# First-half PSUM evacuation moved wholly to the Vector engine, weight-sign preparation split by tap parity, and output stores cut in two

A Trainium2 kernel in raw Bass, reviewed for correctness before it was run.

## The reference

~~~python
import numpy as np
import jax
import jax.numpy as jnp
def _softmax(x, axis=-1):
    return jax.nn.softmax(x, axis=axis)
def _gelu(x):
    return jax.nn.gelu(x, approximate=True)
def _silu(x):
    return jax.nn.silu(x)
def _sigmoid(x):
    return jax.nn.sigmoid(x)
def _layernorm(x, axis=-1, eps=1e-05):
    m = jnp.mean(x, axis=axis, keepdims=True)
    v = jnp.var(x, axis=axis, keepdims=True)
    return (x - m) / jnp.sqrt(v + eps)
def _scatter_add(tgt, idx, src, axis=0):
    return tgt.at[idx].add(src)
def _segment_sum(src, seg, n):
    return jax.ops.segment_sum(src, seg, n)
kernel_name = 'mk_conv_preact_d1_conv_nchw256_r4_00f009'
def setup_inputs(seed: int=0):
    np.random.seed(seed)
    _w = jnp.asarray
    def _rec_inputs():
        import jax
        import jax.numpy as jnp
        _gk = jax.random.key(seed)
        x = -0.0002091 + 1 * jax.random.normal(jax.random.fold_in(_gk, 1), (32, 64, 56, 56), jnp.float32)
        return x
    x = _rec_inputs()
    def _L0_conv_setup():
        import jax, jax.numpy as jnp
        import numpy as np
        BOUND = 1.0
        key = jax.random.key(seed)
        kx, kw = jax.random.split(key)
        x = jax.random.normal(kx, (32, 64, 56, 56), dtype=jnp.float32)
        fan_in = 64 * 3 * 3
        fan_out = 64 * 3 * 3
        std = 2.0 * np.sqrt(2.0 / (fan_in + fan_out))
        W = jax.random.normal(kw, (64, 64, 3, 3), dtype=jnp.float32) * std
        return {'x': x, 'W': W}
    _L0_conv_all = _L0_conv_setup()
    _L0_conv_in = {k: v for k, v in _L0_conv_all.items() if k in ('W',)}
    del _L0_conv_all
    return {'x': x, 'L0_conv_W': _L0_conv_in['W']}
def reference(x, L0_conv_W):
    import jax
    import jax.numpy as jnp
    def _L0_conv_ref(x, W):
        import jax, jax.numpy as jnp
        import numpy as np
        BOUND = 1.0
        cw = jnp.clip(W, -BOUND, BOUND)
        bw = cw + jax.lax.stop_gradient(jnp.sign(W) - cw)
        out = jax.lax.conv_general_dilated(x, bw, window_strides=(1, 1), padding=((1, 1), (1, 1)), dimension_numbers=('NCHW', 'OIHW', 'NCHW'))
        return out
    def _gn(v, G=32, eps=1e-05):
        B_, C_, H_, W_ = v.shape
        g = v.reshape(B_, G, C_ // G, H_, W_)
        m = jnp.mean(g, axis=(2, 3, 4), keepdims=True)
        s = jnp.var(g, axis=(2, 3, 4), keepdims=True)
        return ((g - m) / jnp.sqrt(s + eps)).reshape(v.shape)
    def _ln_c(v, eps=1e-06):
        m = jnp.mean(v, axis=1, keepdims=True)
        s = jnp.var(v, axis=1, keepdims=True)
        return (v - m) / jnp.sqrt(s + eps)
    def _ln_t(v, eps=1e-05):
        m = jnp.mean(v, axis=-1, keepdims=True)
        s = jnp.var(v, axis=-1, keepdims=True)
        return (v - m) / jnp.sqrt(s + eps)
    def _to_tokens(v):
        B_, C_, H_, W_ = v.shape
        return v.reshape(B_, C_, H_ * W_).transpose(0, 2, 1)
    def _from_tokens(t, like):
        B_, C_, H_, W_ = like.shape
        return t.transpose(0, 2, 1).reshape(B_, C_, H_, W_)
    x = x + _L0_conv_ref(_gn(x), L0_conv_W)
    return x
_drawn_inputs = setup_inputs
def setup_inputs(seed=0):
    import zlib
    import numpy as np
    out = dict(_drawn_inputs(seed))
    spreads = {}
    factors = {}
    for name, (base, spread) in spreads.items():
        noise = np.random.default_rng([zlib.crc32(name.encode()), seed]).standard_normal(out[name].shape)
        drawn = base * np.exp(spread * noise) if base else spread * noise
        out[name] = jnp.asarray(drawn.astype(out[name].dtype))
    for name, factor in factors.items():
        out[name] = (out[name] * factor).astype(out[name].dtype)
    return out
~~~

## The kernel before

This version passed the check below.

~~~python
from contextlib import ExitStack
import concourse.bass as bass
from concourse import mybir
F32 = mybir.dt.float32
F16 = mybir.dt.float16
ALU = mybir.AluOpType
ACT = mybir.ActivationFunctionType
GROUPS = 32
EPS = 1e-5
SCALE = 2.0 ** 9
XRING = 8
HRING = 3
NRING = 2
WARM_UP = (14, 5)
def conv_preact_kernel(nc: bass.Bass, x: bass.AP, w: bass.AP, out: bass.AP):
    B, C, H, W = x.shape
    CO, _, KH, KW = w.shape
    assert 2 * C == 128 and CO == C and C // GROUPS == 2 and KH == KW == 3
    assert (C // GROUPS) * H * W * SCALE ** 2 < 65504.0 ** 2
    PAIRS = B // 2
    HW = H * W
    TAPS = KH * KW
    BR = 7
    BN = BR * W
    NB = H // BR
    assert NB == 8 and BN <= 512
    CUTS = [0, 15, 29, 43, 56]
    CHUNKS = list(zip(CUTS[:-1], CUTS[1:]))
    NC = len(CHUNKS)
    SN = 8 * W
    NS = HW // SN
    PARTS = [range(0, 2), range(2, 4), range(4, 6), range(6, NS)]
    PARTS0 = [range(0, 2), range(2, 4), range(4, 5), range(5, 6), range(6, NS)]
    assert PAIRS % XRING == 0 and (PAIRS - 1) % HRING == 0
    HI_OF_FIRST = 3
    x_pairs = x.rearrange("(n b) c h w -> n (b c) (h w)", b=2)
    out_pairs = out.rearrange("(n b) c h w -> n (b c) (h w)", b=2)
    with ExitStack() as ctx:
        def sb(name, shape, dt):
            return ctx.enter_context(nc.sbuf_tensor(name, shape, dt))
        def sem(name):
            return ctx.enter_context(nc.semaphore(name))
        xbuf = sb("xbuf", [128, XRING, HW], F32)
        xnorm = sb("xnorm", [128, NRING, HW], F32)
        his = sb("his", [128, HRING, HW], F16)
        los = sb("los", [128, HRING, HW], F16)
        moved = sb("moved", [128, 2, BN], F32)
        w_raw = sb("w_raw", [CO, C * TAPS], F32)
        w_sign = sb("w_sign", [CO, C * TAPS], F16)
        blank = sb("blank", [128, BN], F16)
        w_taps = sb("w_taps", [128, TAPS, CO], F16)
        ident = sb("ident", [CO, CO], F16)
        stats = sb("stats", [128, 2, 2 * NS, 6], F32)
        group = sb("group", [128, 2], F32)
        var, std, inv, dev = [sb(name, [128, 1], F32) for name in ("var", "std", "inv", "dev")]
        coef = sb("coef", [128, XRING, 2], F32)
        zero = sb("zero", [128, 1], F32)
        small = sb("small", [128, 1], F32)
        warm = sb("warm", [128, 1], F32)
        psum = ctx.enter_context(nc.psum_tensor("psum", [128, 8, 512], F32))
        x0_loaded = [sem(f"x0_loaded{h}") for h in range(len(PARTS0))]
        loaded = [[sem(f"loaded{s}_{h}") for h in range(len(PARTS))] for s in range(XRING)]
        stored = [[sem(f"stored{s}_{g}") for g in range(2)] for s in range(XRING)]
        last_added = sem("last_added")
        last_stored = sem("last_stored")
        w_loaded = sem("w_loaded")
        w_step = sem("w_step")
        ident_step = sem("ident_step")
        zero_ready = sem("zero_ready")
        blank_ready = sem("blank_ready")
        w_turned = sem("w_turned")
        w_ready = sem("w_ready")
        stats_ready = sem("stats_ready")
        coef_step = sem("coef_step")
        group_ready = sem("group_ready")
        std_ready = sem("std_ready")
        coef_ready = sem("coef_ready")
        xnorm_first = sem("xnorm_first")
        xnorm_ready = sem("xnorm_ready")
        hi_first = sem("hi_first")
        hi_ready = sem("hi_ready")
        lo_ready = sem("lo_ready")
        conv_done = sem("conv_done")
        straight0 = sem("straight0")
        evacuated1 = sem("evacuated1")
        moved_ready = sem("moved_ready")
        added = sem("added")
        LOW, HIGH, ALL = slice(0, 64), slice(64, 128), slice(0, 128)
        def rows(t, a, b):
            return t[:, a * W:b * W].rearrange("p (h w) -> p h w", w=W)
        def xnorm_done(pair, c):
            return c - 1 if pair == 0 else 2 + (pair - 1) * NC + c + 1
        def hi_done(pair, c):
            return c if pair == 0 else HI_OF_FIRST + (pair - 1) * NC + c + 1
        def lo_done(pair, c):
            return pair * NC + c + 1
        def x_blocks(lanes, s, g, odd):
            half = xbuf[lanes, s, g * 4 * BN:(g + 1) * 4 * BN]
            return half.rearrange("p (k o m) -> p k o m", k=2, o=2)[:, :, odd, :]
        def psum_blocks(lanes, g, odd):
            return psum[lanes, 4 * g + 2 * odd:4 * g + 2 * odd + 2, 0:BN]
        def bank_of(n):
            return n // 4 * 4 + n % 2 * 2 + n % 4 // 2
        LAST = [(0, 4), (4, BR)]
        LAST_BANK = {(6, 0): bank_of(6), (7, 0): bank_of(7), (6, 1): 0, (7, 1): 2}
        def last_part(image, lanes, n, part):
            r0, r1 = LAST[part]
            return image[lanes, (n * BR + r0) * W:(n * BR + r1) * W]
        def last_rows(blocks, part):
            r0, r1 = LAST[part]
            return blocks.rearrange("p (n m) -> p n m", n=2)[:, :, r0 * W:r1 * W]
        block = ctx.enter_context(nc.Block())
        @block.sync
        def _(sp):
            for h, pieces in enumerate(PARTS0):
                part = slice(pieces[0] * SN, (pieces[-1] + 1) * SN)
                sp.dma_start(xbuf[:, 0, part], x_pairs[0][:, part]).then_inc(x0_loaded[h], 16)
            sp.dma_start(w_raw[:], w.rearrange("o c h w -> o (c h w)")).then_inc(w_loaded, 16)
            sp.wait_ge(x0_loaded[2], 16)
            def load(pair, h):
                s = pair % XRING
                part = slice(PARTS[h][0] * SN, (PARTS[h][-1] + 1) * SN)
                if pair >= XRING and h == 0:
                    for g in range(2):
                        sp.wait_ge(stored[s][g], 16 * (pair // XRING))
                sp.dma_start(xbuf[:, s, part], x_pairs[pair][:, part]).then_inc(loaded[s][h], 16)
            def load_after(phases):
                pair, h = 2 + (phases + 2) // 4, (phases + 2) % 4
                if pair < PAIRS:
                    sp.wait_ge(conv_done, phases)
                    load(pair, h)
            def store(pair, g):
                s = pair % XRING
                part = slice(g * 4 * BN, (g + 1) * 4 * BN)
                if g == 0:
                    sp.wait_ge(straight0, pair + 1)
                    sp.wait_ge(added, pair + 1)
                else:
                    sp.wait_ge(evacuated1, 3 * (pair + 1))
                sp.dma_start(out_pairs[pair][:, part], xbuf[:, s, part]).then_inc(stored[s][g], 16)
            for h in range(4):
                load(1, h)
            for h in range(3):
                load(2, h)
            for phases in range(1, 4):
                load_after(phases)
            for pair in range(PAIRS - 1):
                load_after(4 * pair + 4)
                store(pair, 0)
                load_after(4 * pair + 5)
                store(pair, 1)
                load_after(4 * pair + 6)
                load_after(4 * pair + 7)
            last = PAIRS - 1
            s = last % XRING
            for k in range(3):
                sp.wait_ge(last_added, 3 * (k + 1))
                part = slice(2 * k * BN, 2 * (k + 1) * BN)
                sp.dma_start(out_pairs[last][:, part], xbuf[:, s, part]).then_inc(last_stored, 16)
            sp.wait_ge(last_added, 12)
            sp.dma_start(last_rows(out_pairs[last][:, 6 * BN:8 * BN], 0),
                         last_rows(xbuf[:, s, 6 * BN:8 * BN], 0)).then_inc(last_stored, 16)
            sp.wait_ge(last_added, 13)
            sp.dma_start(last_part(out_pairs[last], ALL, 6, 1), last_part(xbuf[:, s, :], ALL, 6, 1)).then_inc(last_stored, 16)
            sp.wait_ge(last_added, 15)
            sp.dma_start(last_part(out_pairs[last], ALL, 7, 1), last_part(xbuf[:, s, :], ALL, 7, 1)).then_inc(last_stored, 16)
            for s in range(XRING):
                for g in range(2):
                    sp.wait_ge(stored[s][g], 16 * ((PAIRS - 1 - s + XRING - 1) // XRING))
            sp.wait_ge(last_stored, 6 * 16)
        @block.gpsimd
        def _(pool):
            nc.gpsimd.memset(blank[:], 0.0).then_inc(blank_ready, 1)
            nc.gpsimd.memset(ident[:], 0.0).then_inc(ident_step, 1)
            pool.wait_ge(ident_step, 1)
            nc.gpsimd.affine_select(out=ident[:], in_=ident[:], compare_op=ALU.not_equal, fill=1.0,
                                    base=0, pattern=[[-1, CO]], channel_multiplier=1).then_inc(ident_step, 1)
            def lo(pair, c):
                a, b = CHUNKS[c]
                if pair == 0 and c < 2:
                    pool.wait_ge(xnorm_first, c + 1)
                if pair == 0 and c == 0:
                    pool.wait_ge(hi_first, 1)
                else:
                    pool.wait_ge(hi_ready, hi_done(pair, c))
                nc.gpsimd.tensor_tensor(rows(los[:, pair % HRING, :], a, b), rows(xnorm[:, pair % NRING, :], a, b),
                                        rows(his[:, pair % HRING, :], a, b), ALU.subtract).then_inc(lo_ready, 1)
            def add(pair):
                s = pair % XRING
                pool.wait_ge(moved_ready, 2 * (pair + 1))
                nc.gpsimd.tensor_tensor(x_blocks(ALL, s, 0, 1), moved[:], x_blocks(ALL, s, 0, 1),
                                        ALU.add).then_inc(added, 1)
            for c in range(NC):
                lo(0, c)
            for pair in range(1, PAIRS):
                add(pair - 1)
                lo(pair, 0)
                lo(pair, 1)
                lo(pair, 2)
                lo(pair, 3)
        @block.scalar
        def _(act):
            def deviation(pair):
                act.wait_ge(group_ready, pair + 1)
                nc.scalar.activation(std[:], group[:, 1:2], ACT.Sqrt, bias=small[:],
                                     scale=0.25 / SCALE ** 2).then_inc(std_ready, 1)
            def normalise(pair, c):
                a, b = CHUNKS[c]
                s = pair % XRING
                if pair >= NRING:
                    act.wait_ge(lo_ready, lo_done(pair - NRING, NC - 1))
                nc.scalar.activation(xnorm[:, pair % NRING, a * W:b * W], xbuf[:, s, a * W:b * W], ACT.Identity,
                                     bias=coef[:, s, 1:2], scale=coef[:, s, 0:1]).then_inc(xnorm_ready, 1)
            def hi(pair, c):
                a, b = CHUNKS[c]
                if pair >= HRING:
                    act.wait_ge(conv_done, 4 * (pair - HRING + 1))
                act.wait_ge(xnorm_ready, xnorm_done(pair, c))
                nc.scalar.copy(his[:, pair % HRING, a * W:b * W],
                               xnorm[:, pair % NRING, a * W:b * W]).then_inc(hi_ready, 1)
            def move(pair):
                act.wait_ge(conv_done, 4 * pair + 2)
                if pair >= 1:
                    act.wait_ge(added, pair)
                nc.scalar.mul(moved[LOW], psum_blocks(HIGH, 0, 1), 1.0 / SCALE).then_inc(moved_ready, 1)
                nc.scalar.mul(moved[HIGH], psum_blocks(LOW, 0, 1), 1.0 / SCALE).then_inc(moved_ready, 1)
            act.wait_ge(zero_ready, 2)
            nc.scalar.activation(warm[:], zero[:], ACT.Sqrt, bias=zero[:])
            act.wait_ge(w_loaded, 16)
            nc.scalar.activation(w_sign[:], w_raw[:], ACT.Sign, bias=zero[LOW]).then_inc(w_step, 1)
            deviation(0)
            act.wait_ge(w_turned, 1)
            nc.scalar.copy(w_taps[:, 0:8, :], psum[:, 0, :].rearrange("p (t o) -> p t o", o=CO)).then_inc(w_ready, 1)
            nc.scalar.copy(w_taps[:, 8, :], psum[:, 1, 0:CO]).then_inc(w_ready, 1)
            act.wait_ge(coef_ready, 2)
            a, b = CHUNKS[1]
            nc.scalar.activation(his[:, 0, a * W:b * W], xbuf[:, 0, a * W:b * W], ACT.Identity,
                                 bias=coef[:, 0, 1:2], scale=coef[:, 0, 0:1]).then_inc(hi_ready, 1)
            normalise(0, 2)
            normalise(0, 3)
            hi(0, 2)
            hi(0, 3)
            move(0)
            deviation(1)
            for pair in range(1, PAIRS):
                if pair > 1:
                    move(pair - 1)
                act.wait_ge(coef_ready, 2 * (pair + 1))
                normalise(pair, 0)
                if pair == 1:
                    hi(pair, 0)
                normalise(pair, 1)
                if pair > 1:
                    hi(pair, 0)
                normalise(pair, 2)
                hi(pair, 1)
                hi(pair, 2)
                normalise(pair, 3)
                if pair + 1 < PAIRS:
                    deviation(pair + 1)
                hi(pair, 3)
        @block.vector
        def _(dve):
            nc.vector.memset(zero[:], 0.0).then_inc(zero_ready, 1)
            nc.vector.memset(small[:], EPS * 0.25 / SCALE ** 2).then_inc(zero_ready, 1)
            STEPS = 4
            def piece_stats(pair, n):
                s = pair % XRING
                for h, pieces in enumerate(PARTS):
                    if pair and n == pieces[0]:
                        dve.wait_ge(loaded[s][h], 16 * (pair // XRING + (s > 0)))
                nc.vector.bn_stats(stats[:, pair % 2, n, :], xbuf[:, s, n * SN:(n + 1) * SN]).then_inc(stats_ready, 1)
            def swap(pair):
                dve.wait_ge(stats_ready, (pair + 1) * NS)
                nc.vector.stream_shuffle(stats[:, pair % 2, NS:2 * NS, :], stats[:, pair % 2, 0:NS, :],
                                         [i ^ 1 for i in range(32)]).then_inc(coef_step, 1)
            def aggregate(pair):
                dve.wait_ge(coef_step, pair * STEPS + 1)
                nc.vector.bn_aggr(group[:], stats[:, pair % 2]).then_inc(group_ready, 1)
            def variance(pair):
                dve.wait_ge(group_ready, pair + 1)
                nc.vector.tensor_scalar(var[:], group[:, 1:2], 0.25 / SCALE ** 2, EPS * 0.25 / SCALE ** 2,
                                        ALU.mult, ALU.add).then_inc(coef_step, 1)
            def inverse(pair):
                dve.wait_ge(std_ready, pair + 1)
                nc.vector.reciprocal(inv[:], std[:]).then_inc(coef_step, 1)
            def newton(pair):
                dve.wait_ge(coef_step, pair * STEPS + 3)
                nc.vector.tensor_scalar(dev[:], var[:], inv[:], std[:], ALU.mult, ALU.add).then_inc(coef_step, 1)
            def scale(pair):
                dve.wait_ge(coef_step, pair * STEPS + 4)
                nc.vector.reciprocal(coef[:, pair % XRING, 0:1], dev[:]).then_inc(coef_ready, 1)
            def bias(pair):
                dve.wait_ge(coef_ready, 2 * pair + 1)
                nc.vector.tensor_scalar(coef[:, pair % XRING, 1:2], group[:, 0:1], coef[:, pair % XRING, 0:1], -1.0,
                                        ALU.mult, ALU.mult).then_inc(coef_ready, 1)
            def normalise_first(c):
                a, b = CHUNKS[c]
                nc.vector.tensor_scalar(xnorm[:, 0, a * W:b * W], xbuf[:, 0, a * W:b * W],
                                        coef[:, 0, 0:1], coef[:, 0, 1:2], ALU.mult, ALU.add).then_inc(xnorm_first, 1)
            def hi_of_first():
                a, b = CHUNKS[0]
                dve.wait_ge(coef_ready, 1)
                nc.vector.tensor_scalar(his[:, 0, a * W:b * W], xbuf[:, 0, a * W:b * W],
                                        group[:, 0:1], coef[:, 0, 0:1], ALU.subtract, ALU.mult).then_inc(hi_first, 1)
            def evacuate(pair, g, lanes, of, odd, done):
                xs = x_blocks(lanes, pair % XRING, g, odd)
                nc.vector.scalar_tensor_tensor(xs, psum_blocks(of, g, odd), 1.0 / SCALE, xs,
                                               ALU.mult, ALU.add).then_inc(done, 1)
            def evacuate0(pair):
                dve.wait_ge(conv_done, 4 * pair + 2)
                evacuate(pair, 0, ALL, ALL, 0, straight0)
            def evacuate1(pair, k):
                dve.wait_ge(conv_done, 4 * pair + 4)
                lanes, of, odd = [(ALL, ALL, 0), (LOW, HIGH, 1), (HIGH, LOW, 1)][k]
                evacuate(pair, 1, lanes, of, odd, evacuated1)
            for h, pieces in enumerate(PARTS0):
                dve.wait_ge(x0_loaded[h], 16)
                for n in pieces:
                    piece_stats(0, n)
            swap(0)
            aggregate(0)
            variance(0)
            inverse(0)
            newton(0)
            scale(0)
            hi_of_first()
            bias(0)
            dve.wait_ge(coef_ready, 2)
            normalise_first(0)
            normalise_first(1)
            for n in range(NS):
                piece_stats(1, n)
            swap(1)
            aggregate(1)
            variance(1)
            inverse(1)
            newton(1)
            scale(1)
            bias(1)
            evacuate0(0)
            for n in range(NS):
                piece_stats(2, n)
            for pair in range(1, PAIRS):
                nxt = pair + 1 < PAIRS
                after = pair + 2 < PAIRS
                if nxt:
                    swap(pair + 1)
                evacuate1(pair - 1, 0)
                if nxt:
                    aggregate(pair + 1)
                evacuate1(pair - 1, 1)
                if nxt:
                    variance(pair + 1)
                evacuate1(pair - 1, 2)
                if after:
                    piece_stats(pair + 2, 0)
                if nxt:
                    inverse(pair + 1)
                if after:
                    piece_stats(pair + 2, 1)
                if nxt:
                    newton(pair + 1)
                    scale(pair + 1)
                    bias(pair + 1)
                if after:
                    for n in range(2, 5):
                        piece_stats(pair + 2, n)
                if pair < PAIRS - 1:
                    evacuate0(pair)
                if after:
                    for n in range(5, NS):
                        piece_stats(pair + 2, n)
            last = PAIRS - 1
            image = xbuf[:, last % XRING, :]
            def evacuate_last(xs, acc):
                nc.vector.scalar_tensor_tensor(xs, acc, 1.0 / SCALE, xs, ALU.mult, ALU.add).then_inc(last_added, 1)
            for k in range(3):
                dve.wait_ge(conv_done, 4 * last + k + 1)
                even, odd = slice(2 * k * BN, (2 * k + 1) * BN), slice((2 * k + 1) * BN, (2 * k + 2) * BN)
                evacuate_last(image[:, even], psum[:, bank_of(2 * k), 0:BN])
                evacuate_last(image[LOW, odd], psum[HIGH, bank_of(2 * k + 1), 0:BN])
                evacuate_last(image[HIGH, odd], psum[LOW, bank_of(2 * k + 1), 0:BN])
            for part in range(2):
                dve.wait_ge(conv_done, 4 * last + 4 + part)
                n = (LAST[part][1] - LAST[part][0]) * W
                evacuate_last(last_part(image, ALL, 6, part), psum[:, LAST_BANK[6, part], 0:n])
                evacuate_last(last_part(image, LOW, 7, part), psum[HIGH, LAST_BANK[7, part], 0:n])
                evacuate_last(last_part(image, HIGH, 7, part), psum[LOW, LAST_BANK[7, part], 0:n])
        @block.tensor
        def _(pe):
            def warm_up(rounds):
                for _ in range(rounds):
                    for lanes, cols, bank in ((LOW, LOW, 4), (HIGH, HIGH, 5), (LOW, HIGH, 6), (HIGH, LOW, 7)):
                        pe.matmul(psum[cols, bank, 0:BN], blank[lanes, 0:CO], blank[lanes, :], start=True, stop=True)
            pe.wait_ge(blank_ready, 1)
            pe.wait_ge(x0_loaded[0], 16)
            warm_up(WARM_UP[0])
            pe.wait_ge(ident_step, 2)
            pe.wait_ge(w_step, 1)
            signs = w_sign[:].rearrange("o (c t) -> o t c", t=TAPS)
            for t in range(TAPS):
                for lanes in (LOW, HIGH):
                    mm = pe.matmul(psum[lanes, t // 8, (t % 8) * CO:(t % 8 + 1) * CO],
                                   signs[:, t, :], ident[:], start=True, stop=True)
            mm.then_inc(w_turned, 1)
            warm_up(WARM_UP[1])
            pe.wait_ge(w_ready, 2)
            ORDER = sorted(range(TAPS), key=lambda t: (abs(t // KW - 1) + abs(t % KW - 1), t))
            def products(slot, half, g, k, t, start, stop):
                dy, dx = t // KW - 1, t % KW - 1
                left, right = max(0, -dx), min(W, W - dx)
                n0 = 4 * g + 2 * k
                for lanes, cols, n in ((LOW, LOW, n0), (HIGH, HIGH, n0), (LOW, HIGH, n0 + 1), (HIGH, LOW, n0 + 1)):
                    a, b = max(n * BR, -dy), min((n + 1) * BR, H - dy)
                    outs = psum[cols, bank_of(n), 0:BN].rearrange("p (h w) -> p h w", w=W)
                    mm = pe.matmul(outs[:, a - n * BR:b - n * BR, left:right], w_taps[lanes, t, :],
                                   rows(half[lanes, slot, :], a + dy, b + dy)[:, :, left + dx:right + dx],
                                   start=start, stop=stop)
                return mm
            def last_products(slot, half, part, t, start, stop):
                dy, dx = t // KW - 1, t % KW - 1
                left, right = max(0, -dx), min(W, W - dx)
                r0, r1 = LAST[part]
                for lanes, cols, n in ((LOW, LOW, 6), (HIGH, HIGH, 6), (LOW, HIGH, 7), (HIGH, LOW, 7)):
                    first = n * BR + r0
                    b = min(n * BR + r1, H - dy)
                    outs = psum[cols, LAST_BANK[n, part], 0:(r1 - r0) * W].rearrange("p (h w) -> p h w", w=W)
                    mm = pe.matmul(outs[:, 0:b - first, left:right], w_taps[lanes, t, :],
                                   rows(half[lanes, slot, :], first + dy, b + dy)[:, :, left + dx:right + dx],
                                   start=start, stop=stop)
                return mm
            def last_phase(slot):
                for part in range(2):
                    for i, t in enumerate(ORDER):
                        last_products(slot, his, part, t, i == 0, False)
                    for i, t in enumerate(reversed(ORDER)):
                        mm = last_products(slot, los, part, t, False, i == TAPS - 1)
                    mm.then_inc(conv_done, 1)
            def phase(slot, g, k):
                for i, t in enumerate(ORDER):
                    products(slot, his, g, k, t, i == 0, False)
            def phase_lo(slot, g, k):
                for i, t in enumerate(reversed(ORDER)):
                    mm = products(slot, los, g, k, t, False, i == TAPS - 1)
                mm.then_inc(conv_done, 1)
            for pair in range(PAIRS):
                slot = pair % HRING
                for g in range(2):
                    if pair == 0 and g == 0:
                        pe.wait_ge(hi_first, 1)
                        phase(slot, 0, 0)
                        pe.wait_ge(hi_ready, hi_done(0, 1))
                        phase(slot, 0, 1)
                        pe.wait_ge(lo_ready, lo_done(0, 0))
                        phase_lo(slot, 0, 0)
                        pe.wait_ge(lo_ready, lo_done(0, 1))
                        phase_lo(slot, 0, 1)
                        continue
                    if pair and g == 0:
                        pe.wait_ge(straight0, pair)
                        pe.wait_ge(moved_ready, 2 * pair)
                    elif pair:
                        pe.wait_ge(evacuated1, 3 * pair)
                    for k in range(2):
                        c = 2 * g + k
                        pe.wait_ge(hi_ready, hi_done(pair, c))
                        if pair == PAIRS - 1 and c == 3:
                            pe.wait_ge(lo_ready, lo_done(pair, c))
                            pe.wait_ge(last_added, 3)
                            last_phase(slot)
                            continue
                        phase(slot, g, k)
                        pe.wait_ge(lo_ready, lo_done(pair, c))
                        phase_lo(slot, g, k)
_INS = ["x", "L0_conv_W"]
def kernel(**inputs):
    import numpy as _np
    import concourse.bacc as _bacc
    from concourse import mybir as _mybir
    from concourse.bass_utils import run_bass_kernel_spmd as _run
    nc = _bacc.Bacc("TRN2", target_bir_lowering=False, num_devices=1)
    arrays, args = {}, []
    for name in _INS:
        a = _np.ascontiguousarray(inputs[name])
        arrays[f"in_{name}_dram"] = a
        args.append(nc.dram_tensor(f"in_{name}_dram", a.shape, _mybir.dt.from_np(a.dtype), kind="ExternalInput").ap())
    shape = tuple(inputs["x"].shape)
    args.append(nc.dram_tensor("out_0_dram", shape, _mybir.dt.float32, kind="ExternalOutput").ap())
    conv_preact_kernel(nc, *args)
    r = _run(nc, [arrays], core_ids=[0])
    return r.results[0]["out_0_dram"]
~~~

## The change

The residual add for the first half of each image pair no longer goes through a ScalarE copy and a GpSimd add. VectorE does it in three fused scale-and-add instructions, as it already does for the second half, which frees ScalarE, GpSimd and the `moved` buffer. The weight signs are laid out tap-first and turned in two batches, five even taps and then four odd taps, so that the first convolution phase can start on the even taps while the odd ones are still being prepared. Stores go out as two DMAs per half, and the early loads of pair 2 are paced by the statistics of pair 1.

~~~diff
--- before.py
+++ after.py
@@ -10,9 +10,9 @@
 SCALE = 2.0 ** 9
 XRING = 8
 HRING = 3
 NRING = 2
-WARM_UP = (14, 5)
+WARM_UP = (14, 6, 1)
 def conv_preact_kernel(nc: bass.Bass, x: bass.AP, w: bass.AP, out: bass.AP):
     B, C, H, W = x.shape
     CO, _, KH, KW = w.shape
     assert 2 * C == 128 and CO == C and C // GROUPS == 2 and KH == KW == 3
@@ -43,11 +43,10 @@
         xbuf = sb("xbuf", [128, XRING, HW], F32)
         xnorm = sb("xnorm", [128, NRING, HW], F32)
         his = sb("his", [128, HRING, HW], F16)
         los = sb("los", [128, HRING, HW], F16)
-        moved = sb("moved", [128, 2, BN], F32)
         w_raw = sb("w_raw", [CO, C * TAPS], F32)
-        w_sign = sb("w_sign", [CO, C * TAPS], F16)
+        w_sign = sb("w_sign", [CO, TAPS, C], F16)
         blank = sb("blank", [128, BN], F16)
         w_taps = sb("w_taps", [128, TAPS, CO], F16)
         ident = sb("ident", [CO, CO], F16)
         stats = sb("stats", [128, 2, 2 * NS, 6], F32)
@@ -80,12 +79,10 @@
         hi_first = sem("hi_first")
         hi_ready = sem("hi_ready")
         lo_ready = sem("lo_ready")
         conv_done = sem("conv_done")
-        straight0 = sem("straight0")
+        evacuated0 = sem("evacuated0")
         evacuated1 = sem("evacuated1")
-        moved_ready = sem("moved_ready")
-        added = sem("added")
         LOW, HIGH, ALL = slice(0, 64), slice(64, 128), slice(0, 128)
         def rows(t, a, b):
             return t[:, a * W:b * W].rearrange("p (h w) -> p h w", w=W)
         def xnorm_done(pair, c):
@@ -121,27 +118,28 @@
                 s = pair % XRING
                 part = slice(PARTS[h][0] * SN, (PARTS[h][-1] + 1) * SN)
                 if pair >= XRING and h == 0:
                     for g in range(2):
-                        sp.wait_ge(stored[s][g], 16 * (pair // XRING))
+                        sp.wait_ge(stored[s][g], 32 * (pair // XRING))
                 sp.dma_start(xbuf[:, s, part], x_pairs[pair][:, part]).then_inc(loaded[s][h], 16)
             def load_after(phases):
                 pair, h = 2 + (phases + 2) // 4, (phases + 2) % 4
                 if pair < PAIRS:
                     sp.wait_ge(conv_done, phases)
                     load(pair, h)
             def store(pair, g):
                 s = pair % XRING
-                part = slice(g * 4 * BN, (g + 1) * 4 * BN)
                 if g == 0:
-                    sp.wait_ge(straight0, pair + 1)
-                    sp.wait_ge(added, pair + 1)
+                    sp.wait_ge(evacuated0, 3 * (pair + 1))
                 else:
                     sp.wait_ge(evacuated1, 3 * (pair + 1))
-                sp.dma_start(out_pairs[pair][:, part], xbuf[:, s, part]).then_inc(stored[s][g], 16)
+                for k in range(2):
+                    part = slice((4 * g + 2 * k) * BN, (4 * g + 2 * k + 2) * BN)
+                    sp.dma_start(out_pairs[pair][:, part], xbuf[:, s, part]).then_inc(stored[s][g], 16)
             for h in range(4):
                 load(1, h)
             for h in range(3):
+                sp.wait_ge(stats_ready, NS + 2 * (h + 1))
                 load(2, h)
             for phases in range(1, 4):
                 load_after(phases)
             for pair in range(PAIRS - 1):
@@ -165,9 +163,9 @@
             sp.wait_ge(last_added, 15)
             sp.dma_start(last_part(out_pairs[last], ALL, 7, 1), last_part(xbuf[:, s, :], ALL, 7, 1)).then_inc(last_stored, 16)
             for s in range(XRING):
                 for g in range(2):
-                    sp.wait_ge(stored[s][g], 16 * ((PAIRS - 1 - s + XRING - 1) // XRING))
+                    sp.wait_ge(stored[s][g], 32 * ((PAIRS - 1 - s + XRING - 1) // XRING))
             sp.wait_ge(last_stored, 6 * 16)
         @block.gpsimd
         def _(pool):
             nc.gpsimd.memset(blank[:], 0.0).then_inc(blank_ready, 1)
@@ -184,17 +182,11 @@
                 else:
                     pool.wait_ge(hi_ready, hi_done(pair, c))
                 nc.gpsimd.tensor_tensor(rows(los[:, pair % HRING, :], a, b), rows(xnorm[:, pair % NRING, :], a, b),
                                         rows(his[:, pair % HRING, :], a, b), ALU.subtract).then_inc(lo_ready, 1)
-            def add(pair):
-                s = pair % XRING
-                pool.wait_ge(moved_ready, 2 * (pair + 1))
-                nc.gpsimd.tensor_tensor(x_blocks(ALL, s, 0, 1), moved[:], x_blocks(ALL, s, 0, 1),
-                                        ALU.add).then_inc(added, 1)
             for c in range(NC):
                 lo(0, c)
             for pair in range(1, PAIRS):
-                add(pair - 1)
                 lo(pair, 0)
                 lo(pair, 1)
                 lo(pair, 2)
                 lo(pair, 3)
@@ -217,35 +209,31 @@
                     act.wait_ge(conv_done, 4 * (pair - HRING + 1))
                 act.wait_ge(xnorm_ready, xnorm_done(pair, c))
                 nc.scalar.copy(his[:, pair % HRING, a * W:b * W],
                                xnorm[:, pair % NRING, a * W:b * W]).then_inc(hi_ready, 1)
-            def move(pair):
-                act.wait_ge(conv_done, 4 * pair + 2)
-                if pair >= 1:
-                    act.wait_ge(added, pair)
-                nc.scalar.mul(moved[LOW], psum_blocks(HIGH, 0, 1), 1.0 / SCALE).then_inc(moved_ready, 1)
-                nc.scalar.mul(moved[HIGH], psum_blocks(LOW, 0, 1), 1.0 / SCALE).then_inc(moved_ready, 1)
             act.wait_ge(zero_ready, 2)
             nc.scalar.activation(warm[:], zero[:], ACT.Sqrt, bias=zero[:])
             act.wait_ge(w_loaded, 16)
-            nc.scalar.activation(w_sign[:], w_raw[:], ACT.Sign, bias=zero[LOW]).then_inc(w_step, 1)
+            raw = w_raw[:].rearrange("o (c t) -> o t c", t=TAPS)
+            nc.scalar.activation(w_sign[:, 0:TAPS:2, :], raw[:, 0:TAPS:2, :], ACT.Sign, bias=zero[LOW]).then_inc(w_step, 1)
             deviation(0)
             act.wait_ge(w_turned, 1)
-            nc.scalar.copy(w_taps[:, 0:8, :], psum[:, 0, :].rearrange("p (t o) -> p t o", o=CO)).then_inc(w_ready, 1)
-            nc.scalar.copy(w_taps[:, 8, :], psum[:, 1, 0:CO]).then_inc(w_ready, 1)
+            nc.scalar.copy(w_taps[:, 0:TAPS:2, :],
+                           psum[:, 0, 0:5 * CO].rearrange("p (t o) -> p t o", o=CO)).then_inc(w_ready, 1)
+            nc.scalar.activation(w_sign[:, 1:TAPS:2, :], raw[:, 1:TAPS:2, :], ACT.Sign, bias=zero[LOW]).then_inc(w_step, 1)
+            act.wait_ge(w_turned, 2)
+            nc.scalar.copy(w_taps[:, 1:TAPS:2, :],
+                           psum[:, 1, 0:4 * CO].rearrange("p (t o) -> p t o", o=CO)).then_inc(w_ready, 1)
             act.wait_ge(coef_ready, 2)
             a, b = CHUNKS[1]
             nc.scalar.activation(his[:, 0, a * W:b * W], xbuf[:, 0, a * W:b * W], ACT.Identity,
                                  bias=coef[:, 0, 1:2], scale=coef[:, 0, 0:1]).then_inc(hi_ready, 1)
             normalise(0, 2)
             normalise(0, 3)
             hi(0, 2)
             hi(0, 3)
-            move(0)
             deviation(1)
             for pair in range(1, PAIRS):
-                if pair > 1:
-                    move(pair - 1)
                 act.wait_ge(coef_ready, 2 * (pair + 1))
                 normalise(pair, 0)
                 if pair == 1:
                     hi(pair, 0)
@@ -306,14 +294,16 @@
             def evacuate(pair, g, lanes, of, odd, done):
                 xs = x_blocks(lanes, pair % XRING, g, odd)
                 nc.vector.scalar_tensor_tensor(xs, psum_blocks(of, g, odd), 1.0 / SCALE, xs,
                                                ALU.mult, ALU.add).then_inc(done, 1)
-            def evacuate0(pair):
+            WHERE = [(ALL, ALL, 0), (LOW, HIGH, 1), (HIGH, LOW, 1)]
+            def evacuate0(pair, k):
                 dve.wait_ge(conv_done, 4 * pair + 2)
-                evacuate(pair, 0, ALL, ALL, 0, straight0)
+                lanes, of, odd = WHERE[k]
+                evacuate(pair, 0, lanes, of, odd, evacuated0)
             def evacuate1(pair, k):
                 dve.wait_ge(conv_done, 4 * pair + 4)
-                lanes, of, odd = [(ALL, ALL, 0), (LOW, HIGH, 1), (HIGH, LOW, 1)][k]
+                lanes, of, odd = WHERE[k]
                 evacuate(pair, 1, lanes, of, odd, evacuated1)
             for h, pieces in enumerate(PARTS0):
                 dve.wait_ge(x0_loaded[h], 16)
                 for n in pieces:
@@ -337,9 +327,10 @@
             inverse(1)
             newton(1)
             scale(1)
             bias(1)
-            evacuate0(0)
+            for k in range(3):
+                evacuate0(0, k)
             for n in range(NS):
                 piece_stats(2, n)
             for pair in range(1, PAIRS):
                 nxt = pair + 1 < PAIRS
@@ -363,14 +354,15 @@
                     newton(pair + 1)
                     scale(pair + 1)
                     bias(pair + 1)
                 if after:
-                    for n in range(2, 5):
+                    for n in range(2, 4):
                         piece_stats(pair + 2, n)
                 if pair < PAIRS - 1:
-                    evacuate0(pair)
+                    for k in range(3):
+                        evacuate0(pair, k)
                 if after:
-                    for n in range(5, NS):
+                    for n in range(4, NS):
                         piece_stats(pair + 2, n)
             last = PAIRS - 1
             image = xbuf[:, last % XRING, :]
             def evacuate_last(xs, acc):
@@ -396,18 +388,18 @@
             pe.wait_ge(blank_ready, 1)
             pe.wait_ge(x0_loaded[0], 16)
             warm_up(WARM_UP[0])
             pe.wait_ge(ident_step, 2)
-            pe.wait_ge(w_step, 1)
-            signs = w_sign[:].rearrange("o (c t) -> o t c", t=TAPS)
-            for t in range(TAPS):
-                for lanes in (LOW, HIGH):
-                    mm = pe.matmul(psum[lanes, t // 8, (t % 8) * CO:(t % 8 + 1) * CO],
-                                   signs[:, t, :], ident[:], start=True, stop=True)
-            mm.then_inc(w_turned, 1)
-            warm_up(WARM_UP[1])
-            pe.wait_ge(w_ready, 2)
-            ORDER = sorted(range(TAPS), key=lambda t: (abs(t // KW - 1) + abs(t % KW - 1), t))
+            for odd in range(2):
+                pe.wait_ge(w_step, odd + 1)
+                for i, t in enumerate(range(odd, TAPS, 2)):
+                    for lanes in (LOW, HIGH):
+                        mm = pe.matmul(psum[lanes, odd, i * CO:(i + 1) * CO], w_sign[:, t, :], ident[:],
+                                       start=True, stop=True)
+                mm.then_inc(w_turned, 1)
+                warm_up(WARM_UP[1 + odd])
+            pe.wait_ge(w_ready, 1)
+            ORDER = [4, 0, 2, 6, 8, 1, 3, 5, 7]
             def products(slot, half, g, k, t, start, stop):
                 dy, dx = t // KW - 1, t % KW - 1
                 left, right = max(0, -dx), min(W, W - dx)
                 n0 = 4 * g + 2 * k
@@ -448,19 +440,21 @@
                 slot = pair % HRING
                 for g in range(2):
                     if pair == 0 and g == 0:
                         pe.wait_ge(hi_first, 1)
-                        phase(slot, 0, 0)
+                        for i, t in enumerate(ORDER):
+                            if t == 1:
+                                pe.wait_ge(w_ready, 2)
+                            products(slot, his, 0, 0, t, i == 0, False)
                         pe.wait_ge(hi_ready, hi_done(0, 1))
                         phase(slot, 0, 1)
                         pe.wait_ge(lo_ready, lo_done(0, 0))
                         phase_lo(slot, 0, 0)
                         pe.wait_ge(lo_ready, lo_done(0, 1))
                         phase_lo(slot, 0, 1)
                         continue
                     if pair and g == 0:
-                        pe.wait_ge(straight0, pair)
-                        pe.wait_ge(moved_ready, 2 * pair)
+                        pe.wait_ge(evacuated0, 3 * pair)
                     elif pair:
                         pe.wait_ge(evacuated1, 3 * pair)
                     for k in range(2):
                         c = 2 * g + k
~~~

## The check

The check is the build for the chip, then a run in the instruction-level simulator with its race detector on. The run must end, and the outputs must be finite and agree with the reference within bounds. The ways it can end:

A. it passes
B. a data race: two accesses to the same memory (SBUF, PSUM or DRAM) that nothing orders, a PSUM bank conflict among them
C. a semaphore race: a wait that different increments can meet, or an increment or clear that is not ordered with a wait and can change what the wait sees
D. deadlock or hang: instructions wait on each other for ever, whether the build finds the cycle, the simulator stops, or the run times out
E. NaN or inf turns up in an output or on the way
F. wrong values: finite, but they differ from the reference by more than the check allows
G. a read of memory that was never written or still holds another tile's data, or an access out of bounds
H. the build refuses the kernel: no space, an operand or instruction that the hardware rules do not allow, or a check of the builder such as low-precision accumulation
I. the chip stops the program with an error

## The review, before the run

Constants: PAIRS=16, NS=7, BN=392, XRING=8, HRING=3, NRING=2.

**Weight pipeline (least trusted).**
- PE waits `w_step` 1, turns the even taps into bank 0 and raises `w_turned` to 1.
- ACT waits for that, copies the even taps (`w_ready` 1), writes the odd signs (`w_step` 2) and waits `w_turned` 2. PE waits `w_step` 2 and turns the odd taps into bank 1. There is no cycle.
- `0:TAPS:2` gives 5 taps against `0:5*CO`, and `1:TAPS:2` gives 4 against `0:4*CO`. All PSUM columns read have been written on both lane halves.
- PE starts on `w_ready` 1. `ORDER = [4, 0, 2, 6, 8, 1, 3, 5, 7]` puts every even tap before t=1, where it waits for 2.
- Meanwhile ACT may be writing `w_taps[:, 1:TAPS:2, :]` with nothing ordering it against PE's even-tap reads. The bytes are disjoint, but the spans interleave.
- A detector that used bounding spans would object. The passing version already had DVE's even blocks and GpSimd's odd blocks of `xbuf` interleaved and unordered, so strides are evidently resolved.
- Banks: phase (0,0) writes banks 0 and 2 while ACT reads bank 1. Bank 0 was released by `w_ready` 1. Phase (0,1) writes banks 1 and 3 only after `w_ready` 2. Warm-up uses banks 4–7. This satisfies the bank × quadrant rule in the Trainium skill's "PSUM — Partial Sum Buffer".
- Tap 4 is still first with `start` and last with `stop`, and it covers the whole block.

**evacuate0.**
- Three increments per pair over pairs 0–14 give 45. PE waits `3 * pair`, at most 45. The store waits `3 * (pair + 1)`, at most 45.
- `psum_blocks(of, 0, 1)` is banks 2–3, and `bank_of(1)`=2, `bank_of(3)`=3. The lane swap matches the matmul's (LOW,HIGH) and (HIGH,LOW) outputs.
- PE rewrites banks 0–3 only after `evacuated0`. While DVE reads them, PE is on banks 4–7.
- The in-place write covers rows 0–27. ACT read rows 0–28 in chunks 0 and 1, ordered through `hi_ready`, PE and `conv_done`. For pair 0, DVE's own reads are ordered through `xnorm_first`, `lo_ready` and `conv_done`.
- Each instruction has one PSUM and one SBUF input, the same form as `evacuate1`.

**Orderings lost with move and add.**
- `los` reuse: `lo` waits `hi_ready`, and `hi` waits `conv_done >= 4 * (pair - HRING + 1)`.
- `xnorm` reuse: `normalise` waits `lo_done(pair - NRING, NC - 1)`.
- `std` and `group` remain ordered by `group_ready` and `std_ready`.
- No removed name is still referenced.

**Stores.**
- Two DMAs of 16 make 32 per half. No wait asks for an intermediate count, so two in flight cannot be confused; only the full sum means landed (skill page "DMA: Bandwidth & Descriptors").
- A reload waits 32. The final wait is 64 for slots 0–6 and 32 for slot 7, whose pair 15 uses `last_stored`.
- The two slices cover 4·BN exactly.

**Progress.**
- `stats_ready` waits of 9, 11 and 13 are met by pair 1's statistics, whose loads were issued earlier on SP.
- At DVE iteration `pair`, pieces 0–3 need loads gated at `conv_done` 4·pair−2 and 4·pair−1.
- `evacuate0(pair)` then needs 4·pair+2, which depends on ACT work whose coefficients came one iteration earlier.
- Pieces 4–6 need loads gated at 4·pair and 4·pair+1, the latter behind `store(pair-1, 0)`, already evacuated. No cycle.

**Tail.** The last pair's banks 0 and 2 are reused after `last_added` 3, as before.

**Numerics and build.** The arithmetic is the same apart from accumulation order. SBUF use and the semaphore count both fall. The stepped slices are new; they give three-dimensional patterns of ordinary kind.

A 0.88, B 0.04, C 0.02, D 0.015, E 0.003, F 0.01, G 0.007, H 0.02, I 0.005

Forecast: A

## The result

The version passed the check. It also gave the right result on a Trainium2 chip.

## Why

No earlier try or partial run is shown. The explanation therefore rests on the code, the passing check and the right result on the chip. The slips named below were not run.

**PSUM banks 0 to 3.** PE refills them for the next pair's first half only after `pe.wait_ge(evacuated0, 3 * pair)`. Each of pairs 0 to 14 raises `evacuated0` three times, once for each of the three `evacuate0` instructions. While `evacuate0` reads these banks, PE works in banks 4 to 7 or waits. Replacing the old `straight0` and `moved_ready` waits with a count of `pair` would have let PE overwrite banks 2 and 3 before the lane-swapped instructions had read them.

**Residual written in place.** `evacuate0` writes rows 0 to 27 of `xbuf`. The normalisation reads the same rows through chunks 0 and 1, which end before row 29. `conv_done` at `4 * pair + 2` comes after both chunks' `hi_ready` and `lo_ready`. For pair 0, chunk 0's `hi` comes from `hi_first` and `xnorm` comes from `xnorm_first`, and PE or GpSimd has waited for both by then. The first-half blocks now have VectorE as their only writer after the load.

**Weights in two batches.** PE turns the even taps into bank 0 and the odd taps into bank 1. ScalarE writes the odd signs after `act.wait_ge(w_turned, 1)`, so no even-tap turn is still reading `w_sign`. After turning the odd taps, PE starts the first phase on `w_ready` 1 and `hi_first` 1, and ScalarE may still be copying odd taps out of bank 1.

That phase writes `bank_of(0)` = 0 and `bank_of(1)` = 2. Bank 0 was released by `w_ready` 1, and bank 1 is first rewritten in `phase(slot, 0, 1)`, after `w_ready` 2. Had the odd taps been turned into bank 2, PE and ScalarE could have met there. The Trainium skill's "PSUM — Partial Sum Buffer" says the chip does not arbitrate such a meeting but raises an error.

**Tap order.** The guard is `if t == 1:`, so it works only because 1 is the first odd entry of `[4, 0, 2, 6, 8, 1, 3, 5, 7]`. With 3 placed before 1, PE could have read an unwritten tap. Tap 4 also stays first, and it is the only tap that covers every block whole, so its `start` opens every element.

**Stores.** Two DMAs of 16 make 32 for each half, and both the reload and the final wait were changed to 32. A reload wait left at 16 could have been met while parts of the stores were still reading the slot. The final waits come to 64 for slots 0 to 6 and 32 for slot 7.

**Progress.** In code order on SP, `load(1, h)` stands before the waits on `stats_ready` for 9, 11 and 13. Pair 1's statistics take the count to 14 and need only those loads and pair 0's coefficients. In the steady loop, VectorE's `evacuate0(pair)` stands after `bias(pair + 1)` and before pieces 4 to 6. The last of these is gated at `conv_done` 4·pair+1, behind `store(pair - 1, 0)`, whose evacuations stand one trip earlier on VectorE, or before the loop for pair 1.

**Not settled.** Nothing printed shows how the detector compares strided spans, how much margin each wait had in time, or whether the change is faster.

## On a chip

The check's race detector counts a PSUM bank conflict among the data races. On the chip such a collision raises an error status and can give wrong data (the Trainium skill, "PSUM — Partial Sum Buffer"). Here the waits and the bank numbers in the code keep them apart, and the chip run reported above gave the right result. How the chip's clock responds to the warm-up counts `(14, 6, 1)` is a matter of speed, and nothing shown measures it.

## The review in hindsight

The forecast was right. The deciding step was to name the weight pipeline as the place of least trust and work it through: bank 0 released by `w_ready` 1, bank 1 not rewritten until `w_ready` 2, and every even tap ahead of t=1 in `ORDER`.

The one doubt left there was whether a detector would object to interleaved spans in `w_taps`. The review answered it by inference from the version before: VectorE's even blocks and GpSimd's odd blocks of `xbuf` were already interleaved and unordered, and that version passed.

The counts for `evacuated0`, `stored` and `stats_ready` were given as numbers and agree with the loops. The review did not spell out that after ScalarE's wait on `w_turned` 1 no even-tap turn is still reading `w_sign`, whose odd taps those turns do not read anyway. Its listed order of events contains that fact, so nothing was lost.

## What to carry to other kernels

When work moves from several engines to one, list every wait that named a removed semaphore and recount its replacement over all trips, as with `evacuated0` at three per pair and `stored` at 32 per half. When preparation is split so that a consumer can start early, check that nothing the consumer writes before the guard lies in a PSUM bank that the late part is still being copied out of, and that the guard stands before the first late item in the consumer's actual order. When DMAs in flight together share a semaphore, wait for the full sum of them and of every DMA issued on it before them, because an intermediate value does not say which of their bytes have landed (the Trainium skill, "DMA: Bandwidth & Descriptors").
